# A change to a kernel

A Trainium2 kernel in raw Bass for eight cores. Each change is traced through the code before it is run; then its result is given, and at the end why.

## The inputs

The reference program's inputs, by name, type and shape, before any split over the cores:

~~~text
L0_attn_x: float32 [2, 4096, 2048]
L0_attn_w_dq: float32 [2048, 128]
L0_attn_gamma_q: float32 [128]
L0_attn_w_uq: float32 [128, 2048]
L0_attn_w_dkv: float32 [2048, 192]
L0_attn_gamma_kv: float32 [128]
L0_attn_w_ukv: float32 [128, 1280]
L0_attn_w_o: float32 [4096, 2048]
L0_ffn_w_up: float32 [4096, 2048]
L0_ffn_w_down: float32 [2048, 4096]
~~~

## The kernel

This version passes the check below. Parts that the changes do not touch are left out, as marked.

~~~python
import contextlib
import numpy as np
import ml_dtypes
import concourse.bass as bass
import concourse.mybir as mybir
from concourse.bass_utils import run_bass_kernel_spmd
F32 = mybir.dt.float32
BF16 = mybir.dt.bfloat16
FP16 = mybir.dt.float16
I32 = mybir.dt.int32
I16 = mybir.dt.int16
AF = mybir.ActivationFunctionType
# ... lines 13 to 16 left out
H, NKV = 16, 4
# ... lines 18 to 23 left out
P = 128
NCH = 8
OWN = 8
# ... lines 27 to 30 left out
    def __init__(self, at=None):
        self.known = at
        self.at = {}
# ... lines 34 to 44 left out
def ap3(tensor, off, dims, row=0):
    return bass.AP(tensor, off + row * dims[0][0], dims)
# ... lines 47 to 50 left out
def attention_pairs():
    pairs = []
    for i in range(OWN):
        for g in range(NKV):
# ... lines 55 to 57 left out
            for kt in range(0, 4 * i, 2):
                runs.append(([(kt, 0, 0, 512), (kt + 1, 0, 512, 512)], False))
# ... lines 60 to 94 left out
def _write(c):
# ... lines 96 to 116 left out
    def sem(name):
        return top.enter_context(nc.semaphore(name))
    with top:
# ... lines 120 to 122 left out
            end[0] += nbytes
            return end[0] - nbytes
        def at(name, cols, dtype, off, rows=P):
            return nc.alloc_sbuf_tensor_at(name, [rows, cols], dtype, offset=off)
        R_W = region(65536)
        R_Q = region(32768)
        R_Y = region(32768)
        R_R = region(24576)
        R_K = region(32768)
        R_I = region(16384)
        R_S = region(4096)
        Q4 = [at(f"q4_{i}", D, BF16, R_Q + 4096 * i) for i in range(OWN)]
        ring = [at(f"ring{i}", D, F32, R_R + 8192 * i) for i in range(3)]
        ring += [at(f"ring{i + 3}", D, F32, R_Y + 8192 * i) for i in range(2)]
        ring += [at("ring5", D, F32, R_I)]
        ringi = [r.bitcast(I32) for r in ring]
        Kf = at("kf", NCH * D, BF16, R_K)
        zt = at("zt", S, BF16, R_Y + 16384)
        E = [at(f"e{i}", 1024, BF16, R_Y + 24576 + 2048 * i) for i in range(3)]
        wuvb = at("wuvb", 8 * CKV, BF16, R_Y + 24576 + 6144)
        o_ = R_W
        xT = [at(f"xT{i}", D, BF16, o_ + 4096 * i) for i in range(6)]
        wdkvb = at("wdkvb", 16 * 192, BF16, o_ + 24576)
        wdqb = at("wdqb", D, BF16, o_ + 30720)
        wuqb = at("wuqb", D, BF16, o_ + 34816)
# ... lines 148 to 157 stand in the diff
        cqT = at("cqT", P, BF16, o_ + 57088)
        wukb = at("wukb", 256, BF16, o_ + 57344)
        bsA = at("bsA", 60, F32, o_ + 58880)
        mvA = at("mvA", 20, F32, o_ + 59136)
        gw0 = at("gw0", 8, F32, o_ + 59456)
        xo = [at(f"xo{i}", 512, BF16, o_ + 59808 + 1024 * i) for i in range(4)]
        wdqf = at("wdqf", D, F32, R_K + 8192)
        wdkvf = at("wdkvf", 16 * 192, F32, R_K + 16384)
        ksq = at("ksq", D, BF16, R_I)
        qsq = at("qsq", D, BF16, R_I + 4096)
        wuqf = at("wuqf", D, F32, R_I + 8192)
        wuvf = at("wuvf", 8 * CKV, F32, R_W)
        Wp = [at(f"wp{h}", D, BF16, R_W + 4096 * h) for h in range(H)]
        wob = [at(f"wob{i}", D, BF16, R_I + 4096 * ((i + 2) % 4)) for i in range(4)]
        Ob = [at(f"ob{i}", 512, BF16, R_S + 1024 * i) for i in range(2)]
        dg = [at(f"dg{i}", 512, BF16, R_S + 2048 + 1024 * i) for i in range(2)]
        ObE = [at(f"obe{i}", 512, BF16, R_W + 59808 + 1024 * i) for i in range(4)]
        dgE = at("dge", 512, BF16, R_W + 55296)
        def ob_of(n):
            return ObE[n] if n < 4 else Ob[n % 2]
        def dg_of(n):
            return dgE if n < 4 else dg[n % 2]
        hT = at("hT", 32 * 1024, BF16, R_W)
        hTi = at("hTi", 32 * 1024, I16, R_W)
        hmx = at("hmx", 1024, F32, R_I + 8192)
# ... lines 183 to 209 left out
        supv, rsupv, sdnv, rsdnv = small("supv", 1), small("rsupv", 1), small("sdnv", 1), small("rsdnv", 1)
        sq1, sq127, srow2 = small("sq1", OWN), small("sq127", OWN), small("srow2", OWN)
        dn1536 = small("dn1536", 1)
        sc = small("sc", 48)
# ... lines 214 to 219 left out
        ps = top.enter_context(nc.psum_tensor("ps", [P, 4096], F32))
        psb = ps.bitcast(BF16)
        psh = ps.bitcast(FP16)
        def bank(b):
            return ps[:, b * 512:(b + 1) * 512]
# ... lines 225 to 238 left out
        pe2, dve2, act2, pool2 = sem("pe_att"), sem("dve_att"), sem("act_att"), sem("pool_att")
# ... lines 240 to 242 left out
        FEW, EARLY = 5, 8
# ... lines 244 to 268 left out
        def consumed(e, item):
# ... lines 270 to 272 left out
            elif kind == "wo":
                e.wait_ge(pool2, c("pool2", "wo", k))
            elif kind == "ws" and k < 48:
                e.wait_ge(dve2, c("dve2", "ws", k))
            elif kind == "ws":
# ... lines 278 to 282 left out
        with nc.Block() as blk:
            @blk.sync
            def _(s):
# ... lines 286 to 295 left out
                for item in STREAM[:N5]:
# ... lines 297 to 300 left out
                    elif item == ("x", 4):
# ... lines 302 to 328 left out
            def _(p):
# ... lines 330 to 339 left out
                def ksquare(r):
# ... lines 341 to 344 left out
                    p.tensor_tensor(ksq[:], k_, k_, op=ALU.mult).then_inc(pool1, 1)
                    c.up("pool1", "ksq", r)
                def qsquare(r):
                    p.wait_ge(act1, c("act1", "qc", r))
                    p.wait_ge(dve1, c("dve1", "qT", r))
                    p.wait_ge(pe1, c("pe1", "qn", r - 1))
                    p.tensor_tensor(qsq[:], Q4[r][:], Q4[r][:], op=ALU.mult).then_inc(pool1, 1)
                    c.up("pool1", "qsq", r)
# ... lines 353 to 358 left out
                p.tensor_tensor(w3, w3, ap3(constf, 2, [[NCF, P], [0, 8], [1, P]]), op=ALU.mult).then_inc(pool1, 1)
# ... lines 360 to 367 left out
                qsquare(6)
                ksquare(7)
                qsquare(7)
                for n in range(32):
# ... lines 372 to 374 left out
                    elif n == 2:
# ... lines 376 to 378 left out
                def clip(n):
                    if n >= 8:
                        p.wait_ge(pe4_, c("pe", "w", n - 8))
                    elif n == 4:
# ... lines 383 to 397 left out
            def _(e):
                def main(r, k):
                    at0 = (r % 2) * 1024
# ... lines 401 to 407 left out
                    for q_ in range(4):
                        dc = 4 * k + q_
                        for j in range(4):
                            if j == 2:
                                e.matmul(ps[:, at0 + 384:at0 + 512],
                                         xo[n % 4][:, q_ * P:(q_ + 1) * P],
                                         wdqb[:, dc * P:(dc + 1) * P], start=False, stop=dc == 15)
                            o_ = at0 + (j // 2) * 512 + (j % 2) * 192
                            i = e.matmul(ps[:, o_:o_ + 192], xT[n % 6][:, q_ * 512 + j * P:q_ * 512 + (j + 1) * P],
# ... lines 417 to 420 left out
                def turn(r):
# ... lines 422 to 428 left out
                    o_ = 2 * ((r % 2) * 1024 + 896)
                    e.transpose(psb[:, o_:o_ + P], cqb[:], iden)
                    for j in range(4):
                        i = e.transpose(psb[64:128, 4 * 1024 + 512 + j * P:4 * 1024 + 512 + (j + 1) * P],
                                        krb[:, j * 64:(j + 1) * 64], iden)
# ... lines 434 to 456 left out
                def qturn(r):
                    e.wait_ge(dve1, c("dve1", "qrope", r))
                    e.wait_ge(act1, c("act1", "uq", r, 2))
                    for h in range(H):
# ... lines 461 to 463 left out
                def knorm(r):
                    e.wait_ge(dve1, c("dve1", "qrope", r))
# ... lines 466 to 471 left out
                def qnorm(r):
# ... lines 473 to 475 left out
                    elif r == 6:
                        e.wait_ge(act1, c("act1", "uq", 7, 0))
                    else:
                        e.wait_ge(dve2, c("dve2", "ot", 3))
# ... lines 480 to 506 left out
                def scores(k):
                    p_ = PAIRS[k]
                    i_, g = p_.n // 4, p_.n % 4
                    at0 = 1536 if k < EARLY and k % 2 else k % 2 * 1024
                    if k >= 2:
                        e.wait_ge(act2, c("act2", "exp", k - 2))
                    elif k == 1:
# ... lines 514 to 516 left out
                    if k == EARLY + 1:
                        e.wait_ge(dve2, c("dve2", "o", 3))
                    for kt, j, o_, w in p_.tiles:
                        ko = (kt // 4) * D + g * 512 + (kt % 4) * P
# ... lines 521 to 524 left out
                        i = e.matmul(ps[:, at0 + o_:at0 + o_ + w], Kf[:, ko:ko + P], rhs, start=True, stop=not p_.diag)
                        if p_.diag:
                            i = e.matmul(ap3(ps, at0 + o_, [[4096, P], [w // 4, 4], [1, 32]]), iden,
# ... lines 528 to 530 left out
                def values(k):
                    p_ = PAIRS[k]
                    e.wait_ge(act2, c("act2", "exp", k))
                    if p_.first and p_.n >= 6:
                        e.wait_ge(dve2, c("dve2", "o", p_.n - 2))
                    elif p_.first and p_.n == 5:
                        e.wait_ge(dve1, c("dve1", "qT", 7))
                    elif p_.first and p_.n == 4:
                        e.wait_ge(dve1, c("dve1", "qred", 6))
                    elif p_.first and p_.n >= 1:
                        e.wait_ge(dve2, c("dve2", "o", p_.n - 1))
                    elif p_.first:
                        e.wait_ge(pool1, c("pool1", "z"))
                    ob = slot_bank(p_.n) * 512
                    for a, (kt, j, o_, w) in enumerate(p_.tiles):
                        dst = ap3(ps, ob + 32 * j, [[4096, P], [P, 4], [1, P - 32 * j]]) if j else ps[:, ob:ob + 512]
                        i = e.matmul(dst, zt[:, kt * P:(kt + 1) * P], E[k % 3][:, o_:o_ + w],
# ... lines 548 to 550 left out
                def unit(u):
# ... lines 552 to 554 left out
                    if u:
                        e.wait_ge(dve2, c("dve2", "wp", u - 1))
# ... lines 557 to 564 left out
                def sums(n):
                    e.wait_ge(dve2, c("dve2", "o", n))
                    if n == 4:
                        e.wait_ge(dve1, c("dve1", "kred", 7))
                    elif n:
                        e.wait_ge(dve2, c("dve2", "ot", n - 1))
                    else:
                        e.wait_ge(act1, c("act1", "qc", 7))
                    for b in range(4):
                        i = e.matmul(bank(norm_bank(n))[:, b:b + 1], ob_of(n)[0:1, b * P:(b + 1) * P], onesb[0:1, 0:1],
                                     start=True, stop=True)
                    i.then_inc(pe2, 1)
                    c.up("pe2", "l", n)
                def spread(n):
                    e.wait_ge(dve2, c("dve2", "dg", n))
                    e.matmul(bank(norm_bank(n)), onesb[:], dg_of(n)[:], start=True, stop=True).then_inc(pe2, 1)
                    c.up("pe2", "bc", n)
# ... lines 582 to 595 left out
                values(2)
                scores(4)
                qturn(7)
                values(3)
                scores(5)
                values(4)
                knorm(7)
                scores(6)
                values(5)
                qnorm(6)
                scores(7)
                values(6)
                scores(8)
                values(7)
                scores(9)
                NP_ = len(PAIRS)
                for k in range(EARLY, NP_ + 5):
                    if k < NP_:
                        e.wait_ge(act2, c("act2", "exp", k))
                    if k + 2 < NP_:
                        scores(k + 2)
                    if k == 20:
                        qnorm(7)
                    elif k == 25:
                        bound(1)
# ... lines 621 to 629 stand in the diff
                    if t:
                        e.wait_ge(dve3, c("dve3", "y", t - 1, k))
                    elif k == 0:
                        e.wait_ge(dve2, c("dve2", "wp", 63))
                    if k == 0:
                        e.wait_ge(dve2, c("dve2", "ot", 4 * t + 3))
                    for h in range(H):
                        i = e.matmul(bank(k), Q4[t][:, h * P:(h + 1) * P], Wp[h][:, k * 512:(k + 1) * 512],
                                     start=h == 0, stop=h == H - 1)
                    i.then_inc(pe3, 1)
                    c.up("pe3", "out", t, k)
                def xturn(t):
                    e.wait_ge(dve3, c("dve3", "xq", t))
                    if t:
                        e.wait_ge(dve3, c("dve3", "xT", t - 1))
                        e.wait_ge(act3, c("act3", "xT", t - 1))
                    else:
                        e.wait_ge(dve3, c("dve3", "su"))
                    for half in range(2):
                        for b in range(8):
                            dc = half * 8 + b
                            i = e.transpose(bankh(6 + half)[:, b * P:(b + 1) * P], xq[t][:, dc * P:(dc + 1) * P], iden16[:])
                        i.then_inc(pe3, 1)
                        c.up("pe3", "xT", t, half)
                for t in range(OWN):
# ... lines 655 to 660 stand in the diff
                        if k == 0 and t >= 2:
                            xturn(t - 2)
                        elif k == 2 and t == 7:
                            xturn(6)
                def up(ic, b, half):
                    bnk = UP_BANK[half][b]
                    if ic:
                        e.wait_ge(dve4_, c("dve", "h", ic - 1, b, half))
                    else:
                        e.wait_ge(dve3, c("dve3", "xT", 4 * half + 3))
                        e.wait_ge(act3, c("act3", "xT", 4 * half + 3))
                        if bnk < 4:
                            e.wait_ge(dve3, c("dve3", "y", 7, bnk))
                        elif bnk == 7:
                            e.wait_ge(dve4_, c("dve", "sd"))
                    last = b == 3 and half == 1
                    for k in range(16):
                        n = ic * 4 + k // 4
                        if k % 4 == 0:
                            e.wait_ge(pool4_, c("pool", "wq", n))
                        i = e.matmul(bank(bnk), wq[n % 8][:, k % 4 * 512 + b * P:k % 4 * 512 + (b + 1) * P],
                                     ap3(xqA, half * 4 * D + k * P, [[OWN * D, P], [D, 4], [1, P]]),
                                     start=k == 0, stop=k == 15)
                        if last and k % 4 == 3:
                            i.then_inc(pe4_, 1)
# ... lines 686 to 688 left out
                        elif ic == 7 and k == 8 and (b, half) == (1, 1):
# ... lines 690 to 702 left out
                def spread_scale(half):
                    e.wait_ge(dve4_, c("dve", "hscale", half))
                    e.wait_ge(dve4_, c("dve", "h", 7, 2 * half, half))
                    for j in range(4):
                        i = e.matmul(bank(SCALE_BANK[half])[:, j * P:(j + 1) * P],
                                     ap3(sc, 24 + 4 * half + j, [[48, P], [0, P]]), idenf[:], start=True, stop=True)
                    i.then_inc(pe4_, 1)
                    c.up("pe", "scale", half)
                def down_first(half):
                    for k in range(32):
# ... lines 713 to 717 left out
                        for q in range(4 * half, 4 * half + 4):
                            if k == 0:
                                if q == 0:
                                    e.wait_ge(dve4_, c("dve", "turned", 0))
                                elif q == 3:
                                    e.wait_ge(dve4_, c("dve", "h", 7, 0, 1))
                                elif q == 4:
                                    e.wait_ge(dve4_, c("dve", "turned", 1))
                                elif q == 5:
                                    e.wait_ge(dve4_, c("dve", "h", 7, 3, 1))
                                elif q == 6:
                                    e.wait_ge(dve4_, c("dve", "round", 0, 15))
                                elif q == 7:
# ... lines 731 to 744 left out
                        elif half == 0 and k == 23:
                            spread_scale(1)
                def down(oc, q, half):
                    if half == 0:
                        if oc > 1:
                            e.wait_ge(dve4_, c("dve", "y", oc - 1, q))
                        elif q == 3:
# ... lines 752 to 769 left out
                for ic in range(8):
                    for half in range(2):
                        for b in range(4):
# ... lines 773 to 775 left out
                            elif ic == 0 and half == 1 and b == 1:
# ... lines 777 to 786 left out
            def _(v):
                def done1(ins, *name):
                    ins.then_inc(dve1, 1)
                    c.up("dve1", *name)
                def own1():
                    v.wait_ge(dve1, c.now("dve1"))
                done1(v.memset(onesf[:], 1.0))
                done1(v.memset(onesb[:], 1.0))
                v.wait_ge(wdkv_landed, 16)
                done1(v.tensor_copy(wdkvb[:], wdkvf[:]), "wdkv")
                v.wait_ge(consts, NCONST)
                done1(v.tensor_scalar(wukb[:], constf[:, 130:386], constf[:, 0:1], None, op0=ALU.mult))
                def wuq_scaled():
                    v.wait_ge(wuq_landed, 16)
                    done1(v.tensor_scalar(wuqb[:], wuqf[:], constf[:, 1:2], None, op0=ALU.mult))
                def norm(r):
                    at0 = (r % 2) * 1024
                    spots = [at0, at0 + 192, at0 + 512, at0 + 704, at0 + 384]
                    v.wait_ge(pe1, c("pe1", "x", 4 * r + 3))
                    for k, o_ in enumerate(spots):
                        done1(v.bn_stats(bsA[:, 6 * k:6 * k + 6], ps[:, o_:o_ + P]))
                    own1()
                    if r:
                        v.wait_ge(act1, c("act1", "rstd", r - 1))
                    for k in range(5):
                        done1(v.bn_aggr(mvA[:, 2 * k:2 * k + 2], bsA[:, 6 * k:6 * k + 6]))
                    own1()
                    var = ap3(mvA, 1, [[20, P], [2, 5]])
                    done1(v.tensor_scalar(var, var, float(EPS), None, op0=ALU.add), "var", r)
                    rk = rkt[r % 2]
                    v.wait_ge(rk_landed[r % 2], 16 * (r // 2 + 1))
# ... lines 818 to 835 stand in the diff
                    v.wait_ge(act1, c("act1", "rstd", r))
                    for k, o_ in enumerate(spots):
                        dst = zt[:, (4 * r + k) * P:(4 * r + k + 1) * P] if k < 4 else cqb[:]
                        done1(v.tensor_scalar(dst, ps[:, o_:o_ + P], mvA[:, 2 * k:2 * k + 1], mvA[:, 2 * k + 1:2 * k + 2],
                                              op0=ALU.subtract, op1=ALU.mult), *(("z", r) if k == 4 else ()))
                def turned(r):
                    v.wait_ge(pe1, c("pe1", "T", r))
                    if r:
                        v.wait_ge(pe1, c("pe1", "kn", r - 1))
                    done1(v.tensor_copy(zT[:], bankb(4)[:, 0:512]), "zT", r)
                    if r:
                        v.wait_ge(pe1, c("pe1", "uq", r - 1))
                    o_ = 2 * ((r % 2) * 1024 + 896)
                    done1(v.tensor_copy(cqT[:], psb[:, o_:o_ + P]), "cqT", r)
                    done1(v.tensor_copy(ap3(Kf, r * D, [[NCH * D, 64], [512, 4], [1, 512]], 64),
                                        ap3(psb, 4 * 1024 + 512, [[8192, 64], [0, 4], [1, 512]], 64)), "kr", r)
# ... lines 852 to 869 stand in the diff
                def qcopy(r):
                    v.wait_ge(pe1, c("pe1", "qT", r))
                    done1(v.tensor_copy(Q4[r][:, 0:1024], bankb(5)), "qT", r)
                def qred(r):
                    v.wait_ge(pe1, c("pe1", "qn", r))
                    done1(v.tensor_reduce(qm[0:4, r:r + 1], bank(NORM_BANK["q", r])[0:4, :], axis=AX.X, op=ALU.max), "qred", r)
                def bound_of(b):
                    lo, hi = BOUNDS[b]
                    own1()
                    done1(v.tensor_reduce(kmx[0:4, :], km[0:4, 0:hi], axis=AX.X, op=ALU.max))
                    own1()
                    done1(v.tensor_scalar(rt[0:4, lo:hi], qm[0:4, lo:hi], kmx[0:4, 0:1], None, op0=ALU.mult), "kq2", b)
                def bound_rows(b):
                    lo, hi = BOUNDS[b]
                    v.wait_ge(act1, c("act1", "root", b))
                    done1(v.tensor_tensor(ap3(ex, 4 * lo, [[32, 4], [4, hi - lo], [1, 4]]),
                                          ap3(rt, lo, [[8, 4], [1, hi - lo], [0, 4]]),
                                          ap3(constb, 0, [[NCB, 4], [0, hi - lo], [1, 4]]), op=ALU.mult), "bound", b)
                def bound_spread(b):
                    lo, hi = BOUNDS[b]
                    v.wait_ge(pe1, c("pe1", "bound", b))
                    done1(v.tensor_scalar(negB[:, 4 * lo:4 * hi], bank(BOUND_BANK[b])[:, 4 * lo:4 * hi], -CSC, None,
                                          op0=ALU.mult), "negB", b)
                for r in range(1, NCH):
                    norm(r - 1)
                    if r == 1:
                        wuq_scaled()
                    if r >= 2:
                        qrope(r - 2)
# ... lines 899 to 906 left out
                qrope(6)
# ... lines 908 to 911 left out
                def done2(ins, *name):
                    ins.then_inc(dve2, 1)
                    c.up("dve2", *name)
                def unnormed(n):
                    v.wait_ge(pe2, c("pe2", "pv", LAST_OF[n]))
                    if n >= 6:
                        v.wait_ge(pe2, c("pe2", "l", n - 2))
                        v.wait_ge(dve2, c("dve2", "ot", n - 2))
                    done2(v.tensor_copy(ob_of(n)[:], bank(slot_bank(n))), "o", n)
                def weigh(n):
# ... lines 922 to 924 left out
                    if n not in (0, 4, 5):
                        v.wait_ge(dve2, c("dve2", "dg", last))
                    done2(v.reciprocal(rec[:, r0:r0 + 4], bank(norm_bank(n))[:, 0:4]))
                    v.wait_ge(dve2, c.now("dve2"))
                    if n not in (0, 4, 5):
                        v.wait_ge(pe2, c("pe2", "bc", last))
                    done2(v.tensor_tensor(ap3(dg_of(n), 0, [[512, P], [P, 4], [1, P]]),
                                          ap3(constb, 0, [[NCB, P], [0, 4], [1, P]]),
                                          ap3(rec, r0, [[12, P], [1, 4], [0, P]]), op=ALU.mult), "dg", n)
                def normed(n):
                    v.wait_ge(pe2, c("pe2", "bc", n))
                    v.wait_ge(dve2, c("dve2", "o", n))
                    done2(v.tensor_tensor(Q4[n // 4][:, n % 4 * 512:(n % 4 + 1) * 512], ob_of(n)[:], bank(norm_bank(n)),
                                          op=ALU.mult), "ot", n)
# ... lines 939 to 941 left out
                def wsums(k):
                    item = ("ws", k)
                    landed(v, item)
                    done2(v.tensor_reduce(wsum[:, k:k + 1], ring[SLOT[item]][:], axis=AX.X, op=ALU.add,
                                          apply_absolute_value=True), "ws", k)
                unnormed(0)
                qrope(7)
# ... lines 949 to 955 left out
                for k in range(EARLY, len(PAIRS) + 5):
# ... lines 957 to 959 left out
                    elif k == 24:
                        bound_rows(1)
                    elif k == 27:
# ... lines 963 to 973 left out
                def done3(ins, *name):
                    ins.then_inc(dve3, 1)
                    c.up("dve3", *name)
# ... lines 977 to 981 left out
                def scale(out, k, dn, own):
                    dn(v.tensor_scalar(sc[:, k:k + 1], out, float(EPS), None, op0=ALU.max))
                    own()
                    dn(v.reciprocal(sc[:, 16 + k:17 + k], sc[:, k:k + 1]))
                    own()
                def wint(n):
                    landed(v, ("wf", n))
                    s_ = SLOT[("wf", n)]
                    done(v.tensor_scalar(ringi[s_][:], ring[s_][:], (rsupv if n < 32 else rsdnv)[:], None, op0=ALU.mult),
                         "wint", n)
                def wmean(which, s, rs, dn, own, *name):
                    dn(v.tensor_scalar(s[:], bank(7)[:, 0:1], 1.0 / float(IFF * D), float(EPS), op0=ALU.mult, op1=ALU.max))
                    own()
                    dn(v.reciprocal(rs[:], s[:]), *name)
                    own()
                def xcopy(t):
                    v.wait_ge(pe3, c("pe3", "xT", t, 0))
                    done3(v.tensor_scalar(xqT[t][:, 0:1024], bankh(6), 1536.0, None, op0=ALU.subtract), "xT", t)
                v.wait_ge(dve2, c.now("dve2"))
                done3(v.memset(wt[:], 0.0))
                done3(v.memset(dn1536[:], -1536.0))
                v.wait_ge(act2, c("act2", "exp", len(PAIRS) - 1))
                done3(v.tensor_copy(iden16[:], iden), "iden16")
                own3()
                done3(v.tensor_reduce(wt[:, 0:1], wsum[:, 0:32], axis=AX.X, op=ALU.add), "wtu")
                for t in range(OWN):
                    for k in range(4):
                        cols = y1[t][:, k * 512:(k + 1) * 512]
                        if t == 7 and k == 3:
                            xcopy(6)
                        v.wait_ge(pe3, c("pe3", "out", t, k))
                        v.wait_ge(xres_landed[t], 16)
# ... lines 1014 to 1024 stand in the diff
                    own3()
                    done3(v.tensor_scalar(r_, r_, float(EPS), None, op0=ALU.add), "var", t)
                    v.wait_ge(act3, c("act3", "rstd", t))
                    done3(v.tensor_scalar(y1[t][:], y1[t][:], m_, r_, op0=ALU.subtract, op1=ALU.mult), "x1", t)
                    own3()
                    done3(v.tensor_reduce(sc[:, 32 + t:33 + t], y1[t][:], axis=AX.X, op=ALU.max, apply_absolute_value=True))
                    own3()
                    scale(sc[:, 32 + t:33 + t], t, done3, own3)
                    done3(v.tensor_scalar(sc[:, 16 + t:17 + t], sc[:, 16 + t:17 + t], 127.0, None, op0=ALU.mult))
                    own3()
                    done3(v.tensor_scalar(xq[t][:], y1[t][:], sc[:, 16 + t:17 + t], 1536.0, op0=ALU.mult, op1=ALU.add),
# ... lines 1036 to 1041 stand in the diff
                own3()
                done3(v.tensor_scalar(sq127[:], sq1[:], 127.0, None, op0=ALU.mult))
                v.wait_ge(act3, c("act3", "ws", 63))
                done3(v.tensor_reduce(wt[:, 2:3], wsum[:, 32:64], axis=AX.X, op=ALU.add), "wtd")
                own3()
                def own():
                    v.wait_ge(dve4_, c.now("dve"))
                def square(ic, b, half):
                    v.wait_ge(act4_, c("act", "relu", ic, b, half))
                    bnk = bank(UP_BANK[half][b])
                    so_far = hmx[:, half * 512:(half + 1) * 512]
                    if ic or b:
                        v.wait_ge(dve4_, c("dve", "hmx", ic, b - 1, half) if b else c("dve", "hmx", ic - 1, 3, half))
                        done(v.tensor_tensor(so_far, bnk, so_far, op=ALU.max), "hmx", ic, b, half)
                    else:
                        v.wait_ge(spilled[2], 16)
                        done(v.tensor_scalar(so_far, bnk, 0.0, None, op0=ALU.max), "hmx", ic, b, half)
                    if (ic, b) == (7, 3):
                        c.at[("dve", "hmx", half)] = c.now("dve")
                    k = (ic * 4 + b) * 1024 + half * 512
                    done(v.tensor_tensor(hT[:, k:k + 512], bnk, rl[(half * 4 + b) % 2][:], op=ALU.mult), "h", ic, b, half)
                def factors(half):
                    rows = slice(4 * half, 4 * half + 4)
                    big, step, factor = (sc[:, o_ + 4 * half:o_ + 4 * half + 4] for o_ in (40, 8, 24))
                    v.wait_ge(pe4_, c("pe", "turn", half))
                    done(v.tensor_reduce(big, ap3(ps, TURN_BANK[half] * 512, [[4096, P], [P, 4], [1, P]]), axis=AX.X, op=ALU.max),
                         "turned", half)
                    own()
                    done(v.tensor_tensor(step, big, big, op=ALU.mult))
                    own()
                    done(v.tensor_tensor(step, step, sq1[:, rows], op=ALU.mult))
# ... lines 1073 to 1077 left out
                    done(v.tensor_tensor(factor, factor, sq127[:, rows], op=ALU.mult), "hscale", half)
                    done(v.tensor_scalar(srow2[:, rows], step, sdnv[:], 1.0 / 127.0, op0=ALU.mult, op1=ALU.mult))
                def hround(half, k):
                    if k == 0:
                        v.wait_ge(pe4_, c("pe", "scale", half))
                        own()
                    at0 = k * 2048 + half * 512
                    spot = [[32 * 1024, P], [1024, 2], [1, 512]]
                    done(v.tensor_tensor(ap3(hTi, at0, spot), ap3(hT, at0, spot),
                                         ap3(ps, SCALE_BANK[half] * 512, [[4096, P], [0, 2], [1, 512]]), op=ALU.mult),
                         "round", half, k)
                def down(oc, q):
                    v.wait_ge(pe4_, c("pe", "down", oc, q, 1))
                    if oc == 0 and q >= 4:
                        v.wait_ge(res_landed[q - 4], 16)
                    cols = y2[q][:, oc * 512:(oc + 1) * 512]
                    done(v.scalar_tensor_tensor(cols, bank(DOWN_BANK[oc][q]), srow2[:, q:q + 1], cols, op0=ALU.mult, op1=ALU.add),
                         "y", oc, q)
                    own()
                    done(v.bn_stats(bst[:, q * 24 + oc * 6:q * 24 + oc * 6 + 6], cols))
                wint_at = {(0, 1): (6,), (0, 3): (7,), (7, 0): (32, 33), (7, 1): (34,), (7, 2): (35,), (7, 3): (36,)}
                for ic in range(1, 7):
                    for k in range(4):
                        wint_at[ic, 2 * k] = (4 * (ic + 1) + k,)
                for ic in range(8):
# ... lines 1103 to 1116 stand in the diff
                            hround(0, 0)
                        elif (ic, j) == (7, 5):
                            hround(0, 1)
                            hround(0, 2)
                        elif (ic, j) == (7, 6):
                            hround(0, 3)
                            wint(37)
                for k in range(4, 16):
                    hround(0, k)
                    if k == 5:
                        wint(38)
                    elif k == 7:
                        wint(39)
                    elif k == 9:
                        factors(1)
                for k in range(5):
                    hround(1, k)
                for q in range(4):
                    down(0, q)
                    hround(1, 5 + q)
                for k in range(9, 16):
                    if k < 13:
                        wint(31 + k)
                    hround(1, k)
                wint_after = {(0, 7): range(44, 52), (1, 1): (52,), (1, 2): (53,), (1, 3): (54,), (1, 4): (55,),
                              (1, 7): range(56, 60), (2, 1): (60,), (2, 2): (61,), (2, 3): (62,), (2, 4): (63,)}
                for oc in range(4):
                    for q in range(OWN):
# ... lines 1145 to 1148 left out
                        if oc == 3:
# ... lines 1150 to 1152 left out
                            done(v.tensor_scalar(mv[:, q * 2 + 1:q * 2 + 2], mv[:, q * 2 + 1:q * 2 + 2], float(EPS), None,
                                                 op0=ALU.add), "mv", q)
                            v.wait_ge(act4_, c("act", "rstd", q))
                            own()
                            if q == 7:
                                done(v.tensor_scalar(off7[:], mv[:, 14:15], mv[:, 15:16], -1.0, op0=ALU.mult, op1=ALU.mult), "off7")
                            for k in range(2 if q == 7 else 1):
                                cols = y2[q][:, k * 512:(k + 1) * 512] if q == 7 else y2[q][:]
                                done(v.tensor_scalar(cols, cols, mv[:, q * 2:q * 2 + 1], mv[:, q * 2 + 1:q * 2 + 2],
                                                     op0=ALU.subtract, op1=ALU.mult), *(("out7", k) if q == 7 else ("out", q)))
            @blk.scalar
            def _(a):
                def done1(ins, *name):
                    ins.then_inc(act1, 1)
                    c.up("act1", *name)
# ... lines 1168 to 1174 left out
                done1(a.activation(wdqb[:], wdqf[:], AF.Copy), "wdq")
                def rstd(r):
                    var = ap3(mvA, 1, [[20, P], [2, 5]])
                    a.wait_ge(dve1, c("dve1", "var", r))
                    done1(a.activation(var, var, AF.Ln))
                    a.wait_ge(act1, c.now("act1"))
                    done1(a.activation(var, var, AF.Exp, scale=-0.5), "rstd", r)
                def qcopy(r):
                    a.wait_ge(pe1, c("pe1", "qT", r))
                    done1(a.activation(Q4[r][:, 1024:2048], bankb(6), AF.Copy), "qc", r)
                def qsquare(r):
                    a.wait_ge(act1, c("act1", "qc", r))
                    a.wait_ge(dve1, c("dve1", "qT", r))
                    if r:
                        a.wait_ge(pe1, c("pe1", "qn", r - 1))
                    done1(a.activation(qsq[:], Q4[r][:], AF.Square), "qsq", r)
                def keys(r):
                    a.wait_ge(pe1, c("pe1", "kn", r))
                    for odd in range(2):
                        done1(a.activation(ap3(Kf, r * D + odd * 512, [[NCH * D, 64], [1024, 2], [1, 512]]),
                                           ap3(ps, 5 * 512, [[4096, 64], [512, 2], [1, 512]], 64 * odd), AF.Copy),
                              *(("kn", r) if odd else ()))
                def ksquare(r):
                    a.wait_ge(act1, c("act1", "kn", r))
                    a.wait_ge(dve1, c("dve1", "kr", r))
                    if r:
                        a.wait_ge(pe1, c("pe1", "kn2", r - 1))
                    done1(a.activation(ksq[:], Kf[:, r * D:(r + 1) * D], AF.Square), "ksq", r)
                def queries(r):
                    a.wait_ge(pe1, c("pe1", "uq", r))
                    if r:
                        a.wait_ge(pe1, c("pe1", "qT", r - 1))
                    for k in range(3):
                        done1(a.activation(ap3(qtok, 32 * k, [[D, P], [P, H], [1, 32]]),
                                           ap3(ps, (4 + k) * 512, [[4096, P], [32, H], [1, 32]]), AF.Copy), "uq", r, k)
                def root(b):
                    lo, hi = BOUNDS[b]
                    a.wait_ge(dve1, c("dve1", "kq2", b))
                    done1(a.activation(rt[0:4, lo:hi], rt[0:4, lo:hi], AF.Ln))
                    a.wait_ge(act1, c.now("act1"))
                    done1(a.activation(rt[0:4, lo:hi], rt[0:4, lo:hi], AF.Exp, scale=0.5), "root", b)
                for r in range(1, NCH):
                    rstd(r - 1)
                    if r + 1 < NCH:
                        table(r + 1)
                    if r >= 2:
# ... lines 1221 to 1231 stand in the diff
                    p_ = PAIRS[k]
                    if p_.first and p_.n in (0, 4 * FEW):
                        a.wait_ge(dve1, c("dve1", "negB", 1 if p_.n else 0))
                    a.wait_ge(pe2, c("pe2", "s", k))
                    if k >= 3:
                        a.wait_ge(pe2, c("pe2", "pv", k - 3))
                    at0 = 1536 if k < EARLY and k % 2 else k % 2 * 1024
                    a.activation(E[k % 3][:, 0:p_.width], ps[:, at0:at0 + p_.width], AF.Exp, scale=CSC,
                                 bias=negB[:, p_.n:p_.n + 1]).then_inc(act2, 1)
# ... lines 1241 to 1248 stand in the diff
                exps(2)
                queries(7)
                exps(3)
                qcopy(7)
                for k in range(4, len(PAIRS)):
                    exps(k)
                    if k == 22:
                        root(1)
                def done3(ins, *name):
                    ins.then_inc(act3, 1)
                    c.up("act3", *name)
                def wsums(k):
                    item = ("ws", k)
                    landed(a, item)
                    done3(a.activation(ring[SLOT[item]][:], ring[SLOT[item]][:], AF.Abs, accum_out=wsum[:, k:k + 1]), "ws", k)
                def xcopy(t):
                    a.wait_ge(pe3, c("pe3", "xT", t, 1))
                    done3(a.activation(xqT[t][:, 1024:2048], bankh(7), AF.Identity, bias=dn1536[:]), "xT", t)
                rest = {-1: (48, 49), 0: (50, 51, 52), 1: (53, 54), 2: (55, 56, 57), 3: (58, 59, 60), 4: (61, 62, 63)}
                for k in rest[-1]:
                    wsums(k)
                for t in range(OWN):
                    if t >= 2:
                        xcopy(t - 2)
                    if t == 7:
                        xcopy(6)
                    r_ = mv1[:, 2 * t + 1:2 * t + 2]
                    a.wait_ge(dve3, c("dve3", "var", t))
                    done3(a.activation(r_, r_, AF.Ln))
                    a.wait_ge(act3, c.now("act3"))
                    done3(a.activation(r_, r_, AF.Exp, scale=-0.5), "rstd", t)
# ... lines 1280 to 1293 left out
                def hconvert(half, k):
                    a.wait_ge(dve4_, c("dve", "round", half, k))
                    at0 = k * 2048 + half * 512
                    spot = [[32 * 1024, P], [1024, 2], [1, 512]]
                    done(a.activation(ap3(hT, at0, spot), ap3(hTi, at0, spot), AF.Copy), "conv", half, k)
# ... lines 1299 to 1302 left out
                for ic in range(8):
                    for j in range(8):
                        relu(ic, j % 4, j // 4)
                        if ic == 0 and j == 2:
                            xcopy(7)
                        elif (ic, j) == (7, 4):
                            reload(0)
                            reload(1)
                        elif (ic, j) == (7, 5):
                            hconvert(0, 0)
                            hconvert(0, 1)
                        elif (ic, j) == (7, 6):
# ... lines 1315 to 1337 left out
def _host_inputs(inputs, core):
# ... lines 1339 to 1355 left out
    cols = np.concatenate([96 * np.arange(H)[:, None] + 32 * k + np.arange(32)[None, :] for k in range(3)]
                          + [1536 + np.arange(512).reshape(H, 32)]).reshape(-1)
# ... lines 1358 to 1360 left out
    def rope_cs(dd):
# ... lines 1362 to 1365 left out
        c_, s_ = np.cos(ang.astype(np.float64)), np.sin(ang.astype(np.float64))
# ... lines 1367 to 1402 left out
~~~

## The check

Each version is built for the chip and then run in the instruction-level simulator with its race detector on. The run must end, and the outputs must be finite and agree with the reference within bounds. A version can fail by a data race, a semaphore race, a deadlock, NaN or inf, wrong values, a read of memory that it has not written, or a refusal by the build. The simulator fills memory that was never written with NaN and refuses most reads of bytes that still belong to an earlier tile.

## Change 1, to the kernel above

~~~diff
--- before.py
+++ after.py
@@ -148,10 +148,8 @@
         qtok = at("qtok", D, BF16, o_ + 38912)
         rkt = [at(f"rkt{i}", 256, F32, o_ + 43008 + 1024 * i) for i in range(2)]
         constf = at("constf", NCF, F32, o_ + 45056)
-        kt1 = at("kt1", 256, F32, o_ + 49152)
-        kt2 = at("kt2", 256, F32, o_ + 50176)
-        qt1 = at("qt1", 512, F32, o_ + 51200)
-        qt2 = at("qt2", 512, F32, o_ + 53248)
+        kt = at("kt", 256, F32, o_ + 49152)
+        qt = at("qt", 512, F32, o_ + 53248)
         zT = at("zT", 512, BF16, o_ + 55296)
         krb = at("krb", 256, BF16, o_ + 56320)
         cqb = at("cqb", P, BF16, o_ + 56832)
@@ -621,9 +619,11 @@
                     if k in UNIT_AT:
                         unit(UNIT_AT[k])
                     for n in SPREAD_AT.get(k, ()):
-                        spread(n)
+                        if n < 31:
+                            spread(n)
                     for n in SUMS_AT.get(k, ()):
-                        sums(n)
+                        if n < 31:
+                            sums(n)
                     if k < NP_:
                         values(k)
                 def out(t, k):
@@ -655,6 +655,11 @@
                     for k in range(4):
                         out(t, k)
                         if t == 0 and k == 0:
+                            sums(31)
+                        elif t == 0 and k == 1:
+                            spread(31)
+                        elif t == 1 and k == 0:
+                            e.wait_ge(dve2, c("dve2", "ot", 31))
                             e.wait_ge(dve3, c("dve3", "wtu"))
                             e.matmul(bank(7)[:, 0:2], onesf[:], wt[:, 0:2], start=True, stop=True).then_inc(pe3, 1)
                             c.up("pe3", "su")
@@ -818,18 +823,18 @@
                     if r == 7:
                         bound_rows(0)
                     half = [[256, P], [128, 2], [64, 2], [2, 32]]
+                    here = [ap3(ps, at0 + P + odd, [[4096, P], [512, 2], [192, 2], [2, 32]]) for odd in range(2)]
+                    cos, sin = (ap3(rk, o_, [[256, P], [64, 2], [32, 2], [1, 32]]) for o_ in (0, 128))
                     for odd in range(2):
-                        here = ap3(ps, at0 + P + odd, [[4096, P], [512, 2], [192, 2], [2, 32]])
-                        done1(v.tensor_tensor(ap3(kt1, odd, half), here,
-                                              ap3(rk, 0, [[256, P], [64, 2], [32, 2], [1, 32]]), op=ALU.mult))
-                        done1(v.tensor_tensor(ap3(kt2, 1 - odd, half), here,
-                                              ap3(rk, 128, [[256, P], [64, 2], [32, 2], [1, 32]]), op=ALU.mult))
+                        done1(v.tensor_tensor(ap3(kt, 1 - odd, half), here[odd], sin, op=ALU.mult))
+                    own1()
+                    for odd in range(2):
+                        done1(v.tensor_tensor(here[odd], here[odd], cos, op=ALU.mult))
                     own1()
                     if r:
                         v.wait_ge(pe1, c("pe1", "T", r - 1))
                     for odd in range(2):
-                        these = [[256, P], [2, P]]
-                        done1(v.tensor_tensor(ap3(krb, odd, these), ap3(kt1, odd, these), ap3(kt2, odd, these),
+                        done1(v.tensor_tensor(ap3(krb, odd, half), here[odd], ap3(kt, odd, half),
                                               op=ALU.add if odd else ALU.subtract), *(("krope", r) if odd else ()))
                     if r == 7:
                         bound_spread(0)
@@ -852,18 +857,18 @@
                 def qrope(r):
                     v.wait_ge(pe1, c("pe1", "uq", r))
                     C_ = ap3(constf, 386 + r * 64, [[NCF, P], [0, H], [1, 32]])
-                    done1(v.tensor_tensor(ap3(qt1, 0, [[512, P], [32, H], [1, 32]]),
-                                          ap3(ps, 7 * 512, [[4096, P], [32, H], [1, 32]]), C_, op=ALU.mult))
+                    here = ap3(ps, 7 * 512, [[4096, P], [32, H], [1, 32]])
                     for odd in range(2):
-                        done1(v.tensor_tensor(ap3(qt2, odd, [[512, P], [32, H], [2, 16]]),
+                        done1(v.tensor_tensor(ap3(qt, odd, [[512, P], [32, H], [2, 16]]),
                                               ap3(ps, 7 * 512 + 1 - odd, [[4096, P], [32, H], [2, 16]]),
                                               ap3(constf, 386 + r * 64 + 32 + odd, [[NCF, P], [0, H], [2, 16]]), op=ALU.mult))
+                    own1()
+                    done1(v.tensor_tensor(here, here, C_, op=ALU.mult))
                     own1()
                     if r:
                         v.wait_ge(pe1, c("pe1", "qT", r - 1))
                     done1(v.tensor_tensor(ap3(qtok, 96, [[D, P], [P, H], [1, 32]]),
-                                          ap3(qt1, 0, [[512, P], [32, H], [1, 32]]),
-                                          ap3(qt2, 0, [[512, P], [32, H], [1, 32]]), op=ALU.add), "qrope", r)
+                                          here, ap3(qt, 0, [[512, P], [32, H], [1, 32]]), op=ALU.add), "qrope", r)
                 def kred(r):
                     v.wait_ge(pe1, c("pe1", "kn2", r))
                     done1(v.tensor_reduce(km[0:4, r:r + 1], bank(7)[0:4, :], axis=AX.X, op=ALU.max), "kred", r)
@@ -1014,11 +1019,9 @@
                         done3(v.tensor_tensor(cols, bank(k), cols, op=ALU.add), "y", t, k)
                         own3()
                         done3(v.bn_stats(bst1[:, t * 24 + k * 6:t * 24 + k * 6 + 6], cols))
-                        if t == 0 and k == 1:
+                        if t == 1 and k == 1:
                             v.wait_ge(pe3, c("pe3", "su"))
                             wmean("su", supv, rsupv, done3, own3, "su")
-                        if k == 1 and t >= 2:
-                            xcopy(t - 2)
                     own3()
                     m_, r_ = mv1[:, 2 * t:2 * t + 1], mv1[:, 2 * t + 1:2 * t + 2]
                     done3(v.bn_aggr(mv1[:, 2 * t:2 * t + 2], bst1[:, t * 24:t * 24 + 24]))
@@ -1036,6 +1039,7 @@
                           "xq", t)
                     done3(v.tensor_scalar(sq1[:, t:t + 1], sc[:, t:t + 1], supv[:], 1.0 / 127.0, op0=ALU.mult, op1=ALU.mult))
                     if 1 <= t <= 6:
+                        xcopy(t - 1)
                         wint(t - 1)
                 own3()
                 done3(v.tensor_tensor(sq1[:], sq1[:], sq1[:], op=ALU.mult))
@@ -1103,14 +1107,14 @@
                     for j in range(8):
                         for n in wint_at.get((ic, j), ()):
                             wint(n)
+                        if (ic, j) == (0, 0):
+                            xcopy(7)
                         if (ic, j) == (7, 4):
                             factors(0)
                         square(ic, j % 4, j // 4)
                         if (ic, j) == (1, 0):
                             done(v.tensor_copy(idenf[:], iden))
-                        if ic == 0 and j == 2:
-                            xcopy(7)
-                        elif ic == 0 and j == 5:
+                        if ic == 0 and j == 5:
                             v.wait_ge(pe4_, c("pe", "sd"))
                             wmean("sd", sdnv, rsdnv, done, own, "sd")
                         elif (ic, j) == (7, 4):
@@ -1221,11 +1225,10 @@
                         queries(r - 2)
                         ksquare(r - 2)
                         qcopy(r - 2)
+                    if 2 <= r < 7:
                         qsquare(r - 2)
-                    if r < 7:
-                        keys(r - 1)
+                    keys(r - 1)
                 root(0)
-                keys(6)
                 a.wait_ge(pe1, c("pe1", "x", 31))
                 a.dma_start(out=wuvf[:], in_=wuv_t).then_inc(wuv_landed, 16)
                 def exps(k):
@@ -1241,8 +1244,9 @@
                     c.up("act2", "exp", k)
                 rstd(7)
                 queries(6)
+                exps(0)
                 ksquare(6)
-                exps(0)
+                qsquare(5)
                 qcopy(6)
                 exps(1)
                 keys(7)
~~~

### Trace

1. Hunks, in the diff's order.
   - Allocation: `kt1, kt2, qt1, qt2` become `kt` (49152, 1024 bytes) and `qt` (53248, 2048 bytes) in R_W.
   - PE attention tail: `sums` and `spread` are skipped for n = 31.
   - PE `out` loop: `sums(31)` follows out(0,0), `spread(31)` follows out(0,1). The `su` matmul into bank 7 moves from after out(0,0) to after out(1,0), with a new wait on `ot` 31.
   - `norm`: the key rope multiplies by cos in place in PSUM, at columns at0+128 onward.
   - `qrope`: the cos product is made in place in bank 7.
   - DVE `out` stage: `wmean("su", ...)` moves from (t,k) = (0,1) to (1,1). `xcopy(t - 2)` at k = 1 becomes `xcopy(t - 1)` at the end of t = 1..6.
   - DVE up stage: `xcopy(7)` moves from after square (0,2) to before square (0,0).
   - ACT: `keys(6)` goes before `root(0)`; `qsquare(5)` leaves the r = 7 trip and runs after `ksquare(6)`; `exps(0)` goes ahead of both.

2. Allocation. `kt` covers 49152..50176 and `qt` 53248..55296, ending where `zT` begins. Nothing grows. The loop variable `kt` in `scores` and `values` is local to those functions, so `norm` still sees the tensor.

3. Key rope. Is each value read before it is overwritten? The two sin products read `here[0]` and `here[1]` and write `kt` at 1 and 0. `own1()` follows, then `here[odd]` times cos is written back, then `own1()` again, then the add or subtract reads both. `here` steps 512 and 192 for the four blocks and `half` steps 128 and 64, so blocks match. Each instruction has one PSUM tensor input and fp32 output; the Trainium skill's PSUM page permits VectorE 4-byte writes and at most one PSUM tensor input, so the operands are legal.

4. Bank sharing during step 3. `turn(r)` transposes into at0+896, which is in the second bank of the pair, but it reads `cqb`, written by the last `z` instruction after `krope`. The next `main` on those banks has its waits in left-out lines; the `z` reads of the same banks were already the later accesses on this queue, and they still are. The instruction counts per `norm` stay at four plus two, so names keep their order.

5. Query rope. The sin parts read bank 7 into `qt`, `own1()` orders them before `here` is overwritten, and a second `own1()` precedes the add. The add now reads bank 7 later than before. `knorm(r)` and `qturn(r)` both wait for `qrope` r, which is that add's own increment. The late read is therefore covered for those users.

6. PE tail. Does moving `sums(31)` past out(0,0) block anything? out(0,0) waits for `wp` 63 and `ot` 3, neither of which is `ot` 31. out(0,1) has no wait of its own at t = 0. `sums(31)` waits for `o` 31 and `ot` 30, and DVE's last `weigh` can then proceed. DVE's placement of `wp` 63 relative to `weigh(31)` is in left-out lines. Outputs use banks 0 to 3, after the loop has waited for every `exp`. `norm_bank` is defined in a left-out line.

7. The `su` matmul. Does the later position starve its reader? PE issues out(1,0), waits for `ot` 31 and `wtu`, then writes bank 7 and increments pe3. DVE reaches its wait at t = 1, k = 1, after out(1,1), so the increment is already ahead in PE order. out(1,0) and out(1,1) need only `y` of t = 0. No cycle appears here.

8. Readers of what `wmean` writes. `wmean("su", supv, rsupv, ...)` writes `supv` through `v.tensor_scalar(s[:], bank(7)[:, 0:1], ...)` and `rsupv` through the reciprocal. `rsupv` is read by `wint`, first at `if 1 <= t <= 6`, so at the end of t = 1, after (1,1). That reader is safe.

9. Does anything read `supv` in trip t = 0? The context line after `"xq", t)` is `done3(v.tensor_scalar(sq1[:, t:t + 1], sc[:, t:t + 1], supv[:], 1.0 / 127.0, ...))`. It is indented inside `for t in range(OWN)` and has no guard on t, while the next line is guarded by `1 <= t <= 6`.
   - Trip 0: y(0,0)..y(0,3), bn_aggr, rstd, x1, scale, xq, then sq1[:,0] with `supv` as pointer scalar.
   - Trip 1: y(1,0), y(1,1), and only now `wmean` writes `supv`.
   The old code wrote it at t = 0, k = 1, ahead of the same read. Both instructions sit on the DVE queue in this order, so the read precedes the write on every schedule.

10. Could `supv` hold something already? It comes from `small("supv", 1)`, and the printed code has no other writer; the memsets before the t loop fill `wt` and `dn1536`. So sq1[:,0] is formed from unwritten bytes, NaN in the simulator. It is then squared in `sq1`, used in `factors(0)` through `step` and `factor`, and reaches `srow2` and the first row tile of the output. Trips 1 to 7 read a valid `supv`.

11. DVE `xcopy` moves. At the end of t, `xcopy(t - 1)` waits for xT(t-1, 0), which PE issues after out(t+1, 0); that needs y(t,0) and an earlier `ot`. For t = 6, xturn(5) follows out(7,0). `xcopy(6)` at (7,3) follows xturn(6), placed after out(7,2). No cycle. The placement of xturn(7) is left out.

12. ACT reorder. `root(0)` now stands behind `keys(6)`, which needs `kn` 6. `norm(7)` on DVE needs `root(0)`, but the DVE loop printed has `norm(r - 1)` only up to 6 before that. The PE order around scores(0), the sixth key norm and the fifth query norm is left out, so whether `exps(0)` ahead of `ksquare(6)` is safe cannot be decided here.

13. Weighing. The in-place PSUM work closes on `own1()` and on the `qrope` and `z` names. The certain fault is the read of `supv` in trip 0 before its only printed writer in trip 1, fixed by queue order and independent of timing. The cause met first is the read of memory never written. The forecast is a failure of that kind.

Verdict before the run: it reads memory that it has not written, or goes out of bounds (chance of passing: 4 in 100).

### Result

The version read memory that it had not written, or went out of bounds.

~~~text
RuntimeError: Attempt to read data for sbuf tensor supv_172 (id: 135) accessed memory that's uninitialized
~~~

## Trying a fix

Steps 9 and 10 found this fault. The message's `supv_172` is the pointer scalar `supv[:]` of the unguarded `sq1[:, t:t + 1]` line, read in trip 0, before `wmean` writes it at (1,1). A repair must form column 0 after that write; one instruction after the loop forms all eight.

~~~diff
--- before.py
+++ after.py
@@ -1038,8 +1038,9 @@
                     done3(v.tensor_scalar(xq[t][:], y1[t][:], sc[:, 16 + t:17 + t], 1536.0, op0=ALU.mult, op1=ALU.add),
                           "xq", t)
-                    done3(v.tensor_scalar(sq1[:, t:t + 1], sc[:, t:t + 1], supv[:], 1.0 / 127.0, op0=ALU.mult, op1=ALU.mult))
                     if 1 <= t <= 6:
                         xcopy(t - 1)
                         wint(t - 1)
+                own3()
+                done3(v.tensor_scalar(sq1[:], sc[:, 0:OWN], supv[:], 1.0 / 127.0, op0=ALU.mult, op1=ALU.mult))
                 own3()
                 done3(v.tensor_tensor(sq1[:], sq1[:], sq1[:], op=ALU.mult))
~~~

Columns 0 to 7 of `sc` keep each trip's clamped maximum, and `own3()` already stands before the new instruction, so `sc` and `supv` are both complete. The added `own3()` orders the squaring. Counts are built by `c.up`, so the names follow. The old run got past attention, which speaks for the ACT reorder. What remains is the up stage, where `xcopy(7)` moved earlier and the place of xturn(7) is left out; a deadlock there is unlikely. Chance of passing: 86 in 100.

The patched version passed the check.

The run confirms that the failing read is gone and that no other failure appears in the simulator; the patched version was not run on a chip. The patch cures the fault. In the diff as printed, the added `own3()` is the one before the new instruction, and the `own3()` that stood already now orders the squaring; the try names the two the other way round. A wait is needed before the squaring. No part of the change is given up: only the per-trip placement of the `sq1` line goes. Column 0 could also have been formed in trip 1, just after `wmean`. No hunk was tested alone.

## Why change 1 failed

The simulator refuses this read of SBUF that was never written, a kind of failure that the check states. The Trainium skill's TensorE page makes the Vector queue a strict FIFO, so issue order alone fixes which of two Vector instructions comes first. Before the change, `wmean` in block (0,1) stood ahead of the first `sq1` instruction on that queue.

A chip would be harmed too, by the code: column 0 would be scaled by whatever bytes `supv` held (not run).

The trace in hindsight. The forecast was right. Step 9 decided it, by setting the unguarded trip-0 read against the trip-1 write.

Step 7 is false in "out(1,0) and out(1,1) need only `y` of t = 0": `if k == 0` also makes out(1,0) wait for `ot` 4·1+3 = 7. That is earlier than the `ot` 31 awaited just after it, so the conclusion stands.

Step 3 is false where it gives each instruction an "fp32 output": the closing add and subtract write `krb`, which is BF16. `krb` lies in SBUF, so the rule on PSUM writes does not touch it and the operands remain legal.

Open doubts rested on left-out lines: `wp` 63 against `weigh(31)` and `norm_bank` in step 6, xturn(7) in step 11, the PE order around `exps(0)` in step 12. The patched version keeps those lines and passes, which settles them for the simulator only.

To carry over. When the write of a shared scalar moves to a later trip of an unrolled loop, list every reader of that scalar and check the earliest trip in which each one runs, especially unguarded lines standing beside guarded ones.
